# A change to a kernel

A Trainium2 kernel in raw Bass. Each change is traced through the code before it is run; then its result is given, and at the end why.

## The inputs

The reference program's inputs, by name, type and shape:

~~~text
x: float32 [32, 512, 512]
ctx_1024: float32 [32, 512, 512]
L0_xattn_Wq: float32 [512, 512]
L0_xattn_bq: float32 [512]
L0_xattn_Wk: float32 [512, 512]
L0_xattn_bk: float32 [512]
L0_xattn_Wv: float32 [512, 512]
L0_xattn_bv: float32 [512]
L0_ffn_W: float32 [512, 512]
L0_ffn_b: float32 [512]
L0_ffn_lora_down: float32 [4, 100]
L0_ffn_lora_up: float32 [50, 4]
L0_ffn_down_aux: float32 [100, 512]
L0_ffn_up_aux: float32 [512, 50]
~~~

## The kernel

This version passes the check below. Lines that stand in the diff are not repeated here, as marked.

~~~python
from contextlib import ExitStack
import concourse.bass as bass
from concourse import mybir
from concourse.alu_op_type import AluOpType as ALU
F32 = mybir.dt.float32
F32R = mybir.dt.float32r
ACT = mybir.ActivationFunctionType
AX_X = mybir.AxisListType.X
P = 128
EPS = 1e-5
def xattn_ffn_kernel(nc, x, ctxT, wq, wk, wvT, wT, bq, bk, bv, b_ffn,
                     lora_downT, lora_upT, down_aux, up_auxT, out):
    B, S, D = x.shape
    NT = D // P
    assert S == D == NT * P and B % 2 == 0 and B >= 4
    DDIM, RANK = lora_downT.shape
    UDIM = up_auxT.shape[0]
    DMA = 16
    with ExitStack() as stack:
        def sb(name, shape, dt=F32):
            return stack.enter_context(nc.sbuf_tensor(name, shape, dt))
        def pair(name, shape):
            return sb(name + "_hi", shape, F32R), sb(name + "_lo", shape, F32R)
        def bank(name):
            return stack.enter_context(nc.psum_tensor(name, [P, 512], F32))
        def sem(name):
            return stack.enter_context(nc.semaphore(name))
        m_hi, m_lo = pair("m", [P, NT, D])
        wv_hi, wv_lo = pair("wv", [P, NT, D])
        wf_hi, wf_lo = pair("wf", [P, NT, D])
        ctx_hi, ctx_lo = pair("ctx", [P, NT, S])
        xnT_hi, xnT_lo = pair("xnT", [P, NT, S])
        gT_hi, gT_lo = pair("gT", [P, NT, S])
        v_hi, v_lo = pair("v", [P, NT, D])
        rowT_hi, rowT_lo = pair("rowT", [P, NT, NT, P])
        x_sb = sb("x_sb", [P, 2, NT, D])
        ctx_raw = sb("ctx_raw", [P, NT, S])
        xn = sb("xn", [P, NT, D])
        row = sb("row", [P, NT, D])
        y_sb = sb("y_sb", [P, 2, D])
# ... lines 41 to 52 stand in the diff
        bq_col = sb("bq_col", [P, NT])
        bk_col = sb("bk_col", [P, NT])
        bv_rows = sb("bv_rows", [P, D])
        b_rows = sb("b_rows", [P, D])
        u_rows = sb("u_rows", [P, D])
        g_bias = sb("g_bias", [P, NT])
        bqbk = sb("bqbk", [P, 1])
        ident = sb("ident", [P, P])
        zeros = sb("zeros", [P, P])
        minus_half = sb("minus_half", [P, 1])
        stats = sb("stats", [P, NT, 6])
        mean_var = sb("mean_var", [P, NT, 2])
        var_eps = sb("var_eps", [P, NT])
        rstd = sb("rstd", [P, NT])
        stats1 = sb("stats1", [P, NT, 6])
        mean_var1 = sb("mean_var1", [P, NT, 2])
        var_eps1 = sb("var_eps1", [P, NT])
        rstd1 = sb("rstd1", [P, NT])
        q_dot_bk = sb("q_dot_bk", [P, 2, NT])
        top = sb("top", [P, NT])
        top_r = sb("top_r", [P, NT])
        shift = sb("shift", [P, NT])
        row_sum = sb("row_sum", [P, NT])
        inv_sum = sb("inv_sum", [P, NT])
        bank_gv = [bank("bank_gv0"), bank("bank_gv1")]
        bank_s = [bank("bank_s0"), bank("bank_s1")]
        bank_af = [bank("bank_af0"), bank("bank_af1")]
        bank_t = [bank("bank_t0"), bank("bank_t1")]
        wqk_in = sem("wqk_in")
# ... lines 82 to 87 stand in the diff
        half_set = sem("half_set")
        bk_spread = sem("bk_spread")
        m_done = sem("m_done")
        m_hi_set = sem("m_hi_set")
        m_lo_set = sem("m_lo_set")
        vec_done = sem("vec_done")
        vec_set = sem("vec_set")
        t_done = sem("t_done")
        t_set = sem("t_set")
        wf_done = sem("wf_done")
        wf_sum = sem("wf_sum")
        wf_hi_set = sem("wf_hi_set")
        wf_lo_set = sem("wf_lo_set")
        wv_hi_set = sem("wv_hi_set")
        wv_lo_set = sem("wv_lo_set")
        ctx_in = sem("ctx_in")
        x_in = [sem(f"x_in{j}") for j in range(NT)]
        y_out = [sem(f"y_out{k}") for k in range(2)]
        g_done = sem("g_done")
        s_done = sem("s_done")
        v_done = sem("v_done")
        a_done = sem("a_done")
        f_done = sem("f_done")
        xnT_done = sem("xnT_done")
        pT_done = sem("pT_done")
        xn1T_done = sem("xn1T_done")
        g_hi_set, g_lo_set = sem("g_hi_set"), sem("g_lo_set")
        v_hi_set, v_lo_set = sem("v_hi_set"), sem("v_lo_set")
        xnT_hi_set, xnT_lo_set = sem("xnT_hi_set"), sem("xnT_lo_set")
        pT_hi_set, pT_lo_set = sem("pT_hi_set"), sem("pT_lo_set")
        xn1T_hi_set, xn1T_lo_set = sem("xn1T_hi_set"), sem("xn1T_lo_set")
        ctx_hi_set, ctx_lo_set = sem("ctx_hi_set"), sem("ctx_lo_set")
        stats_set = sem("stats_set")
        mean_set = sem("mean_set")
        stats_seen = sem("stats_seen")
        eps_set = sem("eps_set")
        rstd_set = sem("rstd_set")
        xn_set = sem("xn_set")
        q_dot_set = sem("q_dot_set")
        xbv_set = sem("xbv_set")
        top_set = sem("top_set")
        top_r_set = sem("top_r_set")
        shift_set = sem("shift_set")
        p_set = sem("p_set")
        inv_set = sem("inv_set")
        x1_set = sem("x1_set")
        stats1_set = sem("stats1_set")
        mean1_set = sem("mean1_set")
        eps1_set = sem("eps1_set")
        rstd1_set = sem("rstd1_set")
        xn1_set = sem("xn1_set")
        x1b_set = sem("x1b_set")
        y_set = sem("y_set")
        def count(b, j):
            return b * NT + (j + 1)
        def tile(j):
            return slice(j * P, (j + 1) * P)
        def full(t):
            return t.bitcast(F32)
        def spread(bank_):
            return bank_[:, :].rearrange("p (c q) -> p c q", c=NT)
        def every_batch(engine, step):
            step(0, 0, first=True)
            with engine.Fori(0, B // 2 - 1) as t:
# ... lines 152 to 185 stand in the diff
                        sp.dma_start(out[b - 1, tile(j), :], y_sb[:, j % 2, :]).then_inc(y_out[j % 2], DMA)
                    if not last:
                        sp.dma_start(x_sb[:, 1 - odd, j, :], x[b + 1, tile(j), :]).then_inc(x_in[j], DMA)
                if not last:
                    sp.wait_ge(ctx_lo_set, count(b, NT - 1))
                    sp.dma_start(ctx_raw[:, :, :], ctxT[b + 1].rearrange("(c p) s -> p c s", p=P)
                                 ).then_inc(ctx_in, DMA)
            every_batch(sp, step)
            for j in range(NT):
                sp.wait_ge(y_set, count(B - 1, j))
                sp.dma_start(out[B - 1, tile(j), :], y_sb[:, j % 2, :]).then_inc(y_out[j % 2], DMA)
            for k in range(2):
# ... lines 198 to 205 stand in the diff
            def hi_of_ctx(b, j):
# ... lines 207 to 223 stand in the diff
                    act.wait_ge(g_done, count(b, j))
                    act.activation(gT_hi[:, j, :], bank_gv[j % 2][:, :], ACT.Identity,
                                   bias=g_bias[:, j:j + 1]).then_inc(g_hi_set, 1)
                def hi_of_x1(j):
# ... lines 228 to 233 stand in the diff
                    hi_of_x1(0)
                    hi_of_x1(1)
                hi_of_g(2)
                if not first:
# ... lines 238 to 260 stand in the diff
                act.activation(rowT_hi[:, j, :, :], spread(bank_t[j % 2]), ACT.Identity).then_inc(xn1T_hi_set, 1)
        @block.gpsimd
        def _(pool):
            pool.memset(ident[:, :], 0.0).then_inc(ident_set, 1)
            pool.wait_ge(ident_set, 1)
            pool.affine_select(out=ident[:, :], in_=ident[:, :], compare_op=ALU.not_equal, fill=1.0, base=0,
                               pattern=[[-1, P]], channel_multiplier=1).then_inc(ident_set, 1)
            pool.memset(minus_half[:, :], -0.5).then_inc(half_set, 1)
            pool.wait_ge(half_set, 1)
            def rstd_of_x(b, j):
                pool.wait_ge(eps_set, count(b, j))
                pool.tensor_tensor(rstd[:, j:j + 1], var_eps[:, j:j + 1], minus_half[:, :], ALU.pow
                                   ).then_inc(rstd_set, 1)
            def add_bv(b, odd, j):
                pool.wait_ge(xn_set, count(b, j))
                pool.tensor_tensor(x_sb[:, odd, j, :], x_sb[:, odd, j, :], bv_rows[:, :], ALU.add
                                   ).then_inc(xbv_set, 1)
            def rows_of_x(b, odd):
                for j in range(NT):
                    rstd_of_x(b, j)
                    if j:
                        add_bv(b, odd, j - 1)
                add_bv(b, odd, NT - 1)
            pool.wait_ge(bias_in, 2 * DMA)
            rows_of_x(0, 0)
            def step(half, odd, first=False, last=False):
                b = half * 2 + odd
                def rstd_of_x1(j):
                    pool.wait_ge(eps1_set, count(b, j))
                    pool.tensor_tensor(rstd1[:, j:j + 1], var_eps1[:, j:j + 1], minus_half[:, :], ALU.pow
                                       ).then_inc(rstd1_set, 1)
                def add_b(j):
                    pool.wait_ge(xn1_set, count(b, j))
                    pool.tensor_tensor(x_sb[:, odd, j, :], x_sb[:, odd, j, :], b_rows[:, :], ALU.add
                                       ).then_inc(x1b_set, 1)
                for j in range(NT):
                    pool.wait_ge(ctx_hi_set, count(b, j))
                    pool.tensor_tensor(ctx_lo[:, j, :], ctx_raw[:, j, :], full(ctx_hi[:, j, :]), ALU.subtract
                                       ).then_inc(ctx_lo_set, 1)
                if not last:
                    rows_of_x(b + 1, 1 - odd)
                for j in range(NT):
                    rstd_of_x1(j)
                    if j:
                        add_b(j - 1)
                add_b(NT - 1)
            every_batch(pool, step)
        @block.vector
        def _(dve):
            dve.memset(zeros[:, :], 0.0).then_inc(zeros_set, 1)
# ... lines 311 to 320 stand in the diff
                dve.wait_ge(written, value)
                dve.sem_inc(stats_seen, 1)
            def stats_of_x(b, odd, j):
                dve.wait_ge(x_in[j], (b + 1) * DMA)
                dve.bn_stats(stats[:, j, :], x_sb[:, odd, j, :]).then_inc(stats_set, 1)
                aggregation_waits(stats_set, count(b, j))
                dve.bn_aggr(mean_var[:, j, :], stats[:, j, :]).then_inc(mean_set, 1)
                dve.wait_ge(mean_set, count(b, j))
                dve.tensor_scalar(var_eps[:, j:j + 1], mean_var[:, j, 1:2], EPS, None, ALU.add
                                  ).then_inc(eps_set, 1)
            def norm_of_x(b, odd, j):
                dve.wait_ge(rstd_set, count(b, j))
                dve.tensor_scalar(xn[:, j, :], x_sb[:, odd, j, :], mean_var[:, j, 0:1], rstd[:, j:j + 1],
                                  ALU.subtract, ALU.mult).then_inc(xn_set, 1)
            def q_dot_bk_of_x(b, odd, j):
                dve.wait_ge(xn_set, count(b, j))
                if j:
                    dve.wait_ge(q_dot_set, count(b, j - 1))
                elif not (isinstance(b, int) and b == 0):
                    dve.wait_ge(q_dot_set, count(b - 1, NT - 1))
                dve.tensor_tensor_reduce(dots[:, :], xn[:, j, :], u_rows[:, :], 1.0, bqbk[:, :], ALU.mult,
                                         ALU.add, q_dot_bk[:, odd, j:j + 1]).then_inc(q_dot_set, 1)
            def lo_of_x(b, j):
                dve.wait_ge(xnT_hi_set, count(b, j))
                lo_of(xnT_lo[:, :, tile(j)], spread(bank_t[1]), xnT_hi[:, :, tile(j)], xnT_lo_set)
            for j in range(NT):
                stats_of_x(0, 0, j)
# ... lines 348 to 379 stand in the diff
                    dve.wait_ge(g_hi_set, count(b, j))
                    dve.scalar_tensor_tensor(gT_lo[:, j, :], bank_gv[j % 2][:, :], g_bias[:, j:j + 1],
                                             full(gT_hi[:, j, :]), ALU.add, ALU.subtract
                                             ).then_inc(g_lo_set, 1)
# ... lines 384 to 404 stand in the diff
                    dve.wait_ge(q_dot_set, count(b, j))
                    dve.tensor_tensor(top_r[:, j:j + 1], top[:, j:j + 1], q_dot_bk[:, odd, j:j + 1], ALU.add
                                      ).then_inc(top_r_set, 1)
# ... lines 408 to 430 stand in the diff
                                             x_sb[:, odd, j, :], ALU.mult, ALU.add).then_inc(x1_set, 1)
                    dve.wait_ge(x1_set, count(b, j))
                    dve.bn_stats(stats1[:, j, :], x_sb[:, odd, j, :]).then_inc(stats1_set, 1)
                    aggregation_waits(stats1_set, count(b, j))
                    dve.bn_aggr(mean_var1[:, j, :], stats1[:, j, :]).then_inc(mean1_set, 1)
                    dve.wait_ge(mean1_set, count(b, j))
                    dve.tensor_scalar(var_eps1[:, j:j + 1], mean_var1[:, j, 1:2], EPS, None, ALU.add
                                      ).then_inc(eps1_set, 1)
# ... lines 439 to 445 stand in the diff
                dve.tensor_tensor(y_sb[:, j % 2, :], bank_af[j % 2][:, :], x_sb[:, odd, j, :], ALU.add
                                  ).then_inc(y_set, 1)
            every_batch(dve, step)
            for j in range(NT):
# ... lines 450 to 456 stand in the diff
                for c in range(NT):
                    (l_hi, l_lo), (r_hi, r_lo) = left(c), right(c)
                    pe.matmul(bank_[:, :], l_hi, r_hi, start=(c == 0), stop=False)
                    pe.matmul(bank_[:, :], l_hi, r_lo, start=False, stop=False)
                    last = pe.matmul(bank_[:, :], l_lo, r_hi, start=False, stop=(c == NT - 1))
                last.then_inc(done, 1)
            def transposes(bank_, source, done):
# ... lines 464 to 478 stand in the diff
                    pe.wait_ge(xnT_lo_set, count(b, j - 1))
                transposes(bank_t[1], xn[:, j, :], xnT_done)
            def transpose_x1(b, j):
                pe.wait_ge(xn1_set, count(b, j))
                transposes(bank_t[j % 2], row[:, j, :], xn1T_done)
            def ffn(b, j):
# ... lines 485 to 512 stand in the diff
                    if j >= 2:
# ... lines 514 to 519 stand in the diff
                            lambda c: (xnT_hi[:, c, :], xnT_lo[:, c, :]), g_done)
                def x1T(j):
                    if first:
                        return
                    if j == 0:
                        pe.wait_ge(pT_lo_set, count(b - 1, NT - 1))
                    elif j == 1:
                        pe.wait_ge(xnT_lo_set, count(b, NT - 1))
                    else:
                        pe.wait_ge(xn1T_lo_set, count(b - 1, j - 2))
                    transpose_x1(b - 1, j)
                g(0)
                g(1)
                x1T(0)
                x1T(1)
                g(2)
                x1T(2)
                x1T(3)
                g(3)
                if not first:
                    for j in range(NT):
                        if j < 2:
                            pe.wait_ge(x1_set, count(b - 1, j + 2))
# ... lines 543 to 561 stand in the diff
                        pe.wait_ge(pT_lo_set, count(b, j - 1))
                    elif not first:
# ... lines 564 to 577 stand in the diff
                    elif not first:
# ... lines 579 to 584 stand in the diff
                    pe.wait_ge(pT_lo_set, count(B - 1, NT - 1))
                elif j >= 2:
                    pe.wait_ge(xn1T_lo_set, count(B - 1, j - 2))
                transpose_x1(B - 1, j)
            for j in range(NT):
                pe.wait_ge(*((x1_set, count(B - 1, j + 2)) if j < 2 else (y_set, count(B - 1, j - 2))))
                ffn(B - 1, j)
_OUT = (32, 512, 512)
def kernel(x, ctx_1024, L0_xattn_Wq, L0_xattn_bq, L0_xattn_Wk, L0_xattn_bk, L0_xattn_Wv, L0_xattn_bv,
           L0_ffn_W, L0_ffn_b, L0_ffn_lora_down, L0_ffn_lora_up, L0_ffn_down_aux, L0_ffn_up_aux):
    import numpy as np
    import concourse.bacc as bacc
    from concourse.bass_utils import run_bass_kernel_spmd
    def column(v):
        return np.asarray(v).reshape(-1, P).T
    def rows(v):
        return np.broadcast_to(np.asarray(v), (P, v.shape[0]))
    def transposed(w):
        return np.swapaxes(np.asarray(w), -1, -2)
    layouts = {
        "x": x,
        "ctxT": transposed(ctx_1024),
        "wq": L0_xattn_Wq,
        "wk": L0_xattn_Wk,
        "wvT": transposed(L0_xattn_Wv),
        "wT": transposed(L0_ffn_W),
        "bq": column(L0_xattn_bq),
        "bk": column(L0_xattn_bk),
        "bv": rows(L0_xattn_bv),
        "b_ffn": rows(L0_ffn_b),
        "lora_downT": transposed(L0_ffn_lora_down),
        "lora_upT": transposed(L0_ffn_lora_up),
        "down_aux": L0_ffn_down_aux,
        "up_auxT": transposed(L0_ffn_up_aux),
    }
    nc = bacc.Bacc("TRN2", target_bir_lowering=False, num_devices=1)
    arrays, args = {}, []
    for name, value in layouts.items():
        a = np.ascontiguousarray(value)
        arrays[f"in_{name}"] = a
        args.append(nc.dram_tensor(f"in_{name}", a.shape, mybir.dt.from_np(a.dtype), kind="ExternalInput").ap())
    args.append(nc.dram_tensor("out_0", _OUT, F32, kind="ExternalOutput").ap())
    xattn_ffn_kernel(nc, *args)
    r = run_bass_kernel_spmd(nc, [arrays], core_ids=[0])
    return r.results[0]["out_0"]
~~~

## The check

Each version is built for the chip and then run in the instruction-level simulator with its race detector on. The run must end, and the outputs must be finite and agree with the reference within bounds. A version can fail by a data race, a semaphore race, a deadlock, NaN or inf, wrong values, a read of memory that it has not written, or a refusal by the build. The simulator fills memory that was never written with NaN and refuses most reads of bytes that still belong to an earlier tile.

## Change 1, to the kernel above

~~~diff
--- before.py
+++ after.py
@@ -41,12 +41,12 @@
         dots = sb("dots", [P, D])
         wk_raw = sb("wk_raw", [P, NT, D])
         wq_raw = x_sb[:, 1, :, :]
-        wvT_raw = ctx_raw
+        wvT_raw = sb("wvT_raw", [P, NT, D])
         wfT_raw = row
         down_sb = sb("down_sb", [DDIM, D])
         up_sb = sb("up_sb", [UDIM, D])
-        t1_sb = sb("t1_sb", [RANK, D])
-        t2_sb = sb("t2_sb", [UDIM, D])
+        t1_sb = y_sb[0:RANK, 0, :]
+        t2_sb = y_sb[0:UDIM, 1, :]
         ldT_sb = sb("ldT_sb", [DDIM, RANK])
         luT_sb = sb("luT_sb", [RANK, UDIM])
         bk_wide = sb("bk_wide", [P, NT, P])
@@ -82,6 +82,7 @@
         wv_in = sem("wv_in")
         zeros_set = sem("zeros_set")
         small_in = sem("small_in")
+        lora_in = sem("lora_in")
         wf_in = sem("wf_in")
         bias_in = sem("bias_in")
         ident_set = sem("ident_set")
@@ -152,34 +153,40 @@
                 step(t, 1)
                 step(t + 1, 0)
             step(B // 2 - 1, 1, last=True)
-        def v_phase(of_v, of_transposes):
-            of_v(0)
-            for j in range(1, NT):
+        def attention_order(of_v, of_scores, of_transposes, of_output):
+            for j in range(NT - 1):
                 of_v(j)
-                of_transposes(j - 1)
-            of_transposes(NT - 1)
+                of_scores(j)
+            of_v(NT - 1)
+            of_transposes(0)
+            of_scores(NT - 1)
+            of_transposes(1)
+            for j in range(NT):
+                of_output(j)
+                if j + 2 < NT:
+                    of_transposes(j + 2)
         block = stack.enter_context(nc.Block())
         @block.sync
         def _(sp):
             sp.dma_start(wq_raw, wq.rearrange("(c p) d -> p c d", p=P)).then_inc(wqk_in, DMA)
             sp.dma_start(wk_raw[:, :, :], wk.rearrange("(c p) d -> p c d", p=P)).then_inc(wqk_in, DMA)
+            for j in range(NT):
+                sp.dma_start(x_sb[:, 0, j, :], x[0, tile(j), :]).then_inc(x_in[j], DMA)
             sp.dma_start(bq_col[:, :], bq).then_inc(small_in, DMA)
             sp.dma_start(bk_col[:, :], bk).then_inc(small_in, DMA)
-            sp.dma_start(ldT_sb[:, :], lora_downT).then_inc(small_in, DMA)
-            sp.dma_start(luT_sb[:, :], lora_upT).then_inc(small_in, DMA)
-            sp.dma_start(down_sb[:, :], down_aux).then_inc(small_in, DMA)
-            sp.dma_start(up_sb[:, :], up_auxT).then_inc(small_in, DMA)
-            for j in range(NT):
-                sp.dma_start(x_sb[:, 0, j, :], x[0, tile(j), :]).then_inc(x_in[j], DMA)
+            sp.dma_start(ctx_raw[:, :, :], ctxT[0].rearrange("(c p) s -> p c s", p=P)).then_inc(ctx_in, DMA)
+            sp.dma_start(wvT_raw[:, :, :], wvT.rearrange("(c p) e -> p c e", p=P)).then_inc(wv_in, DMA)
             sp.dma_start(bv_rows[:, :], bv).then_inc(bias_in, DMA)
             sp.dma_start(b_rows[:, :], b_ffn).then_inc(bias_in, DMA)
-            sp.wait_ge(wv_lo_set, NT)
-            sp.dma_start(ctx_raw[:, :, :], ctxT[0].rearrange("(c p) s -> p c s", p=P)).then_inc(ctx_in, DMA)
+            sp.dma_start(ldT_sb[:, :], lora_downT).then_inc(lora_in, DMA)
+            sp.dma_start(luT_sb[:, :], lora_upT).then_inc(lora_in, DMA)
+            sp.dma_start(down_sb[:, :], down_aux).then_inc(lora_in, DMA)
+            sp.dma_start(up_sb[:, :], up_auxT).then_inc(lora_in, DMA)
+            sp.dma_start(wfT_raw[:, :, :], wT.rearrange("(c p) e -> p c e", p=P)).then_inc(wf_in, DMA)
             def step(half, odd, first=False, last=False):
                 b = half * 2 + odd
                 if first:
-                    sp.wait_ge(m_done, NT)
-                    sp.wait_ge(vec_done, 1)
+                    sp.wait_ge(vec_done, 2)
                 for j in range(NT):
                     if not first:
                         sp.wait_ge(y_set, count(b - 1, j))
@@ -198,8 +205,6 @@
                 sp.wait_ge(y_out[k], DMA * (1 + B * NT // 2))
         @block.scalar
         def _(act):
-            act.dma_start(wvT_raw[:, :, :], wvT.rearrange("(c p) e -> p c e", p=P)).then_inc(wv_in, DMA)
-            act.dma_start(wfT_raw[:, :, :], wT.rearrange("(c p) e -> p c e", p=P)).then_inc(wf_in, DMA)
             def hi_of_x(b, j):
                 act.wait_ge(xnT_done, count(b, j))
                 act.activation(xnT_hi[:, :, tile(j)], spread(bank_t[1]), ACT.Identity).then_inc(xnT_hi_set, 1)
@@ -207,17 +212,14 @@
                 if j == 0:
                     act.wait_ge(ctx_in, (b + 1) * DMA)
                 act.activation(ctx_hi[:, j, :], ctx_raw[:, j, :], ACT.Identity).then_inc(ctx_hi_set, 1)
+            for c in range(NT):
+                act.wait_ge(m_done, c + 1)
+                act.activation(m_hi[:, c, :], bank_gv[c % 2][:, :], ACT.Identity).then_inc(m_hi_set, 1)
+                hi_of_x(0, c)
             act.wait_ge(wv_in, DMA)
             for c in range(NT):
                 act.activation(wv_hi[:, c, :], wvT_raw[:, c, :], ACT.Identity).then_inc(wv_hi_set, 1)
-            for c in range(NT):
-                act.wait_ge(m_done, c + 1)
-                act.activation(m_hi[:, c, :], bank_gv[c % 2][:, :], ACT.Identity).then_inc(m_hi_set, 1)
-            for j in range(NT):
-                hi_of_x(0, j)
-            for c in range(NT):
-                act.wait_ge(wf_sum, c + 1)
-                act.activation(wf_hi[:, c, :], wfT_raw[:, c, :], ACT.Identity).then_inc(wf_hi_set, 1)
+            act.wait_ge(vec_set, 2)
             def step(half, odd, first=False, last=False):
                 b = half * 2 + odd
                 def hi_of_g(j):
@@ -228,6 +230,22 @@
                     act.wait_ge(xn1T_done, count(b - 1, j))
                     act.activation(rowT_hi[:, j, :, :], spread(bank_t[j % 2]), ACT.Identity
                                    ).then_inc(xn1T_hi_set, 1)
+                def hi_of_v(j):
+                    act.wait_ge(v_done, count(b, j))
+                    act.activation(v_hi[:, j, :], bank_gv[j % 2][:, :], ACT.Identity).then_inc(v_hi_set, 1)
+                def probabilities(j):
+                    act.wait_ge(shift_set, count(b, j))
+                    act.activation(row[:, j, :], bank_s[j % 2][:, :], ACT.Exp, bias=shift[:, j:j + 1],
+                                   accum_out=row_sum[:, j:j + 1]).then_inc(p_set, 1)
+                def hi_of_p_and_x(j):
+                    act.wait_ge(pT_done, count(b, j))
+                    act.activation(rowT_hi[:, j, :, :], spread(bank_t[0]), ACT.Identity).then_inc(pT_hi_set, 1)
+                    if not last:
+                        hi_of_x(b + 1, j)
+                if not first:
+                    act.wait_ge(s_done, count(b - 1, NT - 1))
+                for j in range(NT):
+                    hi_of_ctx(b, j)
                 hi_of_g(0)
                 hi_of_g(1)
                 if not first:
@@ -238,23 +256,11 @@
                     hi_of_x1(2)
                     hi_of_x1(3)
                 hi_of_g(3)
-                if not first:
-                    act.wait_ge(v_done, count(b - 1, NT - 1))
-                for j in range(NT):
-                    hi_of_ctx(b, j)
-                for j in range(NT):
-                    act.wait_ge(shift_set, count(b, j))
-                    act.activation(row[:, j, :], bank_s[j % 2][:, :], ACT.Exp, bias=shift[:, j:j + 1],
-                                   accum_out=row_sum[:, j:j + 1]).then_inc(p_set, 1)
-                def hi_of_v(j):
-                    act.wait_ge(v_done, count(b, j))
-                    act.activation(v_hi[:, j, :], bank_gv[j % 2][:, :], ACT.Identity).then_inc(v_hi_set, 1)
-                def hi_of_p_and_x(j):
-                    act.wait_ge(pT_done, count(b, j))
-                    act.activation(rowT_hi[:, j, :, :], spread(bank_t[0]), ACT.Identity).then_inc(pT_hi_set, 1)
-                    if not last:
-                        hi_of_x(b + 1, j)
-                v_phase(hi_of_v, hi_of_p_and_x)
+                if first:
+                    for c in range(NT):
+                        act.wait_ge(wf_sum, c + 1)
+                        act.activation(wf_hi[:, c, :], wfT_raw[:, c, :], ACT.Identity).then_inc(wf_hi_set, 1)
+                attention_order(hi_of_v, probabilities, hi_of_p_and_x, lambda j: None)
             every_batch(act, step)
             for j in range(NT):
                 act.wait_ge(xn1T_done, count(B - 1, j))
@@ -311,10 +317,6 @@
             dve.wait_ge(zeros_set, 1)
             for k in range(2):
                 dve.sem_inc(y_out[k], DMA)
-            dve.wait_ge(small_in, 6 * DMA)
-            for c in range(NT):
-                dve.tensor_scalar(bk_wide[:, c, :], zeros[:, :], bk_col[:, c:c + 1], None, ALU.add
-                                  ).then_inc(bk_spread, 1)
             def lo_of(lo, whole, hi, done):
                 dve.tensor_tensor(lo, whole, full(hi), ALU.subtract).then_inc(done, 1)
             def aggregation_waits(written, value):
@@ -348,32 +350,36 @@
                 if j:
                     norm_of_x(0, 0, j - 1)
             norm_of_x(0, 0, NT - 1)
+            dve.wait_ge(small_in, 2 * DMA)
+            for c in range(NT):
+                dve.tensor_scalar(bk_wide[:, c, :], zeros[:, :], bk_col[:, c:c + 1], None, ALU.add
+                                  ).then_inc(bk_spread, 1)
+            for c in range(NT):
+                dve.wait_ge(m_hi_set, c + 1)
+                lo_of(m_lo[:, c, :], bank_gv[c % 2][:, :], m_hi[:, c, :], m_lo_set)
+                lo_of_x(0, c)
+            dve.wait_ge(vec_done, 1)
+            dve.tensor_copy(g_bias[:, :], bank_s[1][:, 0:NT]).then_inc(vec_set, 1)
+            dve.tensor_copy(bqbk[:, :], bank_s[1][:, NT:NT + 1]).then_inc(vec_set, 1)
+            dve.wait_ge(vec_done, 2)
+            dve.tensor_copy(u_rows[:, :], bank_s[0][:, :]).then_inc(vec_set, 1)
             for c in range(NT):
                 dve.wait_ge(wv_hi_set, c + 1)
                 lo_of(wv_lo[:, c, :], wvT_raw[:, c, :], wv_hi[:, c, :], wv_lo_set)
-            for c in range(NT):
-                dve.wait_ge(m_hi_set, c + 1)
-                lo_of(m_lo[:, c, :], bank_gv[c % 2][:, :], m_hi[:, c, :], m_lo_set)
-            for j in range(NT):
-                lo_of_x(0, j)
-            dve.wait_ge(vec_done, 1)
-            dve.tensor_copy(u_rows[:, :], bank_s[0][:, :]).then_inc(vec_set, 1)
-            dve.wait_ge(vec_done, 2)
-            dve.tensor_copy(g_bias[:, :], bank_s[1][:, 0:NT]).then_inc(vec_set, 1)
-            dve.tensor_copy(bqbk[:, :], bank_s[1][:, NT:NT + 1]).then_inc(vec_set, 1)
-            dve.wait_ge(t_done, 1)
-            dve.tensor_copy(t1_sb[:, :], bank_af[0][0:RANK, :]).then_inc(t_set, 1)
-            dve.wait_ge(t_done, 2)
-            dve.tensor_copy(t2_sb[:, :], bank_af[1][0:UDIM, :]).then_inc(t_set, 1)
-            dve.wait_ge(wf_in, DMA)
-            for c in range(NT):
-                dve.wait_ge(wf_done, c + 1)
-                dve.tensor_tensor(wfT_raw[:, c, :], bank_af[c % 2][:, :], wfT_raw[:, c, :], ALU.add
-                                  ).then_inc(wf_sum, 1)
-            for c in range(NT):
-                dve.wait_ge(wf_hi_set, c + 1)
-                lo_of(wf_lo[:, c, :], wfT_raw[:, c, :], wf_hi[:, c, :], wf_lo_set)
             dve.wait_ge(vec_set, 3)
+            def lora_and_wf():
+                dve.wait_ge(t_done, 1)
+                dve.tensor_copy(t1_sb[:, :], bank_af[0][0:RANK, :]).then_inc(t_set, 1)
+                dve.wait_ge(t_done, 2)
+                dve.tensor_copy(t2_sb[:, :], bank_af[1][0:UDIM, :]).then_inc(t_set, 1)
+                dve.wait_ge(wf_in, DMA)
+                for c in range(NT):
+                    dve.wait_ge(wf_done, c + 1)
+                    dve.tensor_tensor(wfT_raw[:, c, :], bank_af[c % 2][:, :], wfT_raw[:, c, :], ALU.add
+                                      ).then_inc(wf_sum, 1)
+                for c in range(NT):
+                    dve.wait_ge(wf_hi_set, c + 1)
+                    lo_of(wf_lo[:, c, :], wfT_raw[:, c, :], wf_hi[:, c, :], wf_lo_set)
             def step(half, odd, first=False, last=False):
                 b = half * 2 + odd
                 def lo_of_g(j):
@@ -384,21 +390,14 @@
                 def lo_of_x1(j):
                     dve.wait_ge(xn1T_hi_set, count(b - 1, j))
                     lo_of(rowT_lo[:, j, :, :], spread(bank_t[j % 2]), rowT_hi[:, j, :, :], xn1T_lo_set)
-                lo_of_g(0)
-                lo_of_g(1)
-                if not first:
-                    lo_of_x1(0)
-                    lo_of_x1(1)
-                lo_of_g(2)
-                if not first:
-                    lo_of_x1(2)
-                    lo_of_x1(3)
-                lo_of_g(3)
-                for j in range(NT):
-                    if not first:
-                        y_of(half - 1 + odd, 1 - odd, b - 1, j)
-                    q_dot_bk_of_x(b, odd, j)
-                for j in range(NT):
+                def lo_of_v(j):
+                    dve.wait_ge(v_hi_set, count(b, j))
+                    lo_of(v_lo[:, j, :], bank_gv[j % 2][:, :], v_hi[:, j, :], v_lo_set)
+                    if not last:
+                        if j:
+                            norm_of_x(b + 1, 1 - odd, j - 1)
+                        stats_of_x(b + 1, 1 - odd, j)
+                def maximum(j):
                     dve.wait_ge(s_done, count(b, j))
                     dve.tensor_reduce(top[:, j:j + 1], bank_s[j % 2][:, :], AX_X, ALU.max).then_inc(top_set, 1)
                     dve.wait_ge(top_set, count(b, j))
@@ -408,23 +407,17 @@
                     dve.wait_ge(top_r_set, count(b, j))
                     dve.tensor_tensor(shift[:, j:j + 1], q_dot_bk[:, odd, j:j + 1], top_r[:, j:j + 1],
                                       ALU.subtract).then_inc(shift_set, 1)
-                    if not last:
-                        stats_of_x(b + 1, 1 - odd, j)
-                def lo_of_v(j):
-                    if not last:
+                    if j == NT - 1 and not last:
                         norm_of_x(b + 1, 1 - odd, j)
-                    dve.wait_ge(v_hi_set, count(b, j))
-                    lo_of(v_lo[:, j, :], bank_gv[j % 2][:, :], v_hi[:, j, :], v_lo_set)
                 def lo_of_p_and_x(j):
                     dve.wait_ge(pT_hi_set, count(b, j))
                     lo_of(rowT_lo[:, j, :, :], spread(bank_t[0]), rowT_hi[:, j, :, :], pT_lo_set)
                     if not last:
                         lo_of_x(b + 1, j)
-                v_phase(lo_of_v, lo_of_p_and_x)
-                dve.wait_ge(p_set, count(b, NT - 1))
-                dve.reciprocal(inv_sum[:, :], row_sum[:, :]).then_inc(inv_set, 1)
-                dve.wait_ge(inv_set, b + 1)
-                for j in range(NT):
+                def x1_and_its_norm(j):
+                    dve.wait_ge(p_set, count(b, j))
+                    dve.reciprocal(inv_sum[:, j:j + 1], row_sum[:, j:j + 1]).then_inc(inv_set, 1)
+                    dve.wait_ge(inv_set, count(b, j))
                     dve.wait_ge(a_done, count(b, j))
                     dve.wait_ge(xbv_set, count(b, j))
                     dve.scalar_tensor_tensor(x_sb[:, odd, j, :], bank_af[j % 2][:, :], inv_sum[:, j:j + 1],
@@ -439,7 +432,24 @@
                     dve.wait_ge(rstd1_set, count(b, j))
                     dve.tensor_scalar(row[:, j, :], x_sb[:, odd, j, :], mean_var1[:, j, 0:1],
                                       rstd1[:, j:j + 1], ALU.subtract, ALU.mult).then_inc(xn1_set, 1)
-            def y_of(half, odd, b, j):
+                lo_of_g(0)
+                lo_of_g(1)
+                if not first:
+                    lo_of_x1(0)
+                    lo_of_x1(1)
+                lo_of_g(2)
+                if not first:
+                    lo_of_x1(2)
+                    lo_of_x1(3)
+                lo_of_g(3)
+                if first:
+                    lora_and_wf()
+                for j in range(NT):
+                    if not first:
+                        y_of(1 - odd, b - 1, j)
+                    q_dot_bk_of_x(b, odd, j)
+                attention_order(lo_of_v, maximum, lo_of_p_and_x, x1_and_its_norm)
+            def y_of(odd, b, j):
                 dve.wait_ge(f_done, count(b, j))
                 dve.wait_ge(x1b_set, count(b, j))
                 dve.wait_ge(y_out[j % 2], (b * 2 + (1 + j // 2)) * DMA)
@@ -450,7 +460,7 @@
                 dve.wait_ge(xn1T_hi_set, count(B - 1, j))
                 lo_of(rowT_lo[:, j, :, :], spread(bank_t[j % 2]), rowT_hi[:, j, :, :], xn1T_lo_set)
             for j in range(NT):
-                y_of(B // 2 - 1, 1, B - 1, j)
+                y_of(1, B - 1, j)
         @block.tensor
         def _(pe):
             def product(bank_, left, right, done):
@@ -464,15 +474,6 @@
                 for c in range(NT):
                     last = pe.transpose(bank_[:, tile(c)], source[:, tile(c)], ident[:, :])
                 last.then_inc(done, 1)
-            pe.wait_ge(wqk_in, 2 * DMA)
-            for c in range(NT):
-                if c >= 2:
-                    pe.wait_ge(m_lo_set, c - 1)
-                for e in range(NT):
-                    last = pe.matmul(bank_gv[c % 2][:, :], wq_raw[:, e, tile(c)], wk_raw[:, e, :],
-                                     start=(e == 0), stop=(e == NT - 1))
-                last.then_inc(m_done, 1)
-            pe.wait_ge(ident_set, 2)
             def transpose_x(b, j):
                 pe.wait_ge(xn_set, count(b, j))
                 if j:
@@ -485,28 +486,36 @@
                 pe.wait_ge(xn1T_lo_set, count(b, j))
                 product(bank_af[j % 2], lambda c: (rowT_hi[:, j, c, :], rowT_lo[:, j, c, :]),
                         lambda c: (wf_hi[:, c, :], wf_lo[:, c, :]), f_done)
-            for j in range(NT):
-                transpose_x(0, j)
+            pe.wait_ge(ident_set, 2)
+            pe.wait_ge(wqk_in, 2 * DMA)
+            for c in range(NT):
+                if c >= 2:
+                    pe.wait_ge(m_lo_set, c - 1)
+                for e in range(NT):
+                    last = pe.matmul(bank_gv[c % 2][:, :], wq_raw[:, e, tile(c)], wk_raw[:, e, :],
+                                     start=(e == 0), stop=(e == NT - 1))
+                last.then_inc(m_done, 1)
+                transpose_x(0, c)
             pe.wait_ge(bk_spread, NT)
-            for e in range(NT):
-                last = pe.matmul(bank_s[0][:, :], bk_wide[:, e, :], wq_raw[:, e, :], start=(e == 0), stop=(e == NT - 1))
-            last.then_inc(vec_done, 1)
             for c in range(NT + 1):
                 for e in range(NT):
                     left = wk_raw[:, e, tile(c)] if c < NT else bk_wide[:, e, :]
                     last = pe.matmul(bank_s[1][:, c:c + 1], left, bq_col[:, e:e + 1], start=(e == 0), stop=(e == NT - 1))
             last.then_inc(vec_done, 1)
-            pe.matmul(bank_af[0][0:RANK, :], ldT_sb[:, :], down_sb[:, :], start=True, stop=True).then_inc(t_done, 1)
-            pe.wait_ge(t_set, 1)
-            pe.matmul(bank_af[1][0:UDIM, :], luT_sb[:, :], t1_sb[:, :], start=True, stop=True).then_inc(t_done, 1)
-            pe.wait_ge(t_set, 2)
-            for c in range(NT):
-                if c >= 2:
-                    pe.wait_ge(wf_sum, c - 1)
-                pe.matmul(bank_af[c % 2][:, :], t2_sb[:, tile(c)], up_sb[:, :], start=True, stop=True
-                          ).then_inc(wf_done, 1)
-            pe.wait_ge(m_lo_set, NT)
-            pe.wait_ge(vec_set, 3)
+            for e in range(NT):
+                last = pe.matmul(bank_s[0][:, :], bk_wide[:, e, :], wq_raw[:, e, :], start=(e == 0), stop=(e == NT - 1))
+            last.then_inc(vec_done, 1)
+            def lora_and_wf():
+                pe.wait_ge(lora_in, 4 * DMA)
+                pe.matmul(bank_af[0][0:RANK, :], ldT_sb[:, :], down_sb[:, :], start=True, stop=True).then_inc(t_done, 1)
+                pe.wait_ge(t_set, 1)
+                pe.matmul(bank_af[1][0:UDIM, :], luT_sb[:, :], t1_sb[:, :], start=True, stop=True).then_inc(t_done, 1)
+                pe.wait_ge(t_set, 2)
+                for c in range(NT):
+                    if c >= 2:
+                        pe.wait_ge(wf_sum, c - 1)
+                    pe.matmul(bank_af[c % 2][:, :], t2_sb[:, tile(c)], up_sb[:, :], start=True, stop=True
+                              ).then_inc(wf_done, 1)
             def step(half, odd, first=False, last=False):
                 b = half * 2 + odd
                 def g(j):
@@ -514,6 +523,8 @@
                         pe.wait_ge(g_lo_set, count(b, j - 2))
                     elif not first:
                         pe.wait_ge(v_lo_set, count(b - 1, j + 2))
+                    elif j == 0:
+                        pe.wait_ge(m_lo_set, NT)
                     if j == 0:
                         pe.wait_ge(xnT_lo_set, count(b, NT - 1))
                     product(bank_gv[j % 2], lambda c: (m_hi[:, c, tile(j)], m_lo[:, c, tile(j)]),
@@ -543,19 +554,28 @@
                         else:
                             pe.wait_ge(y_set, count(b - 1, j - 2))
                         ffn(b - 1, j)
-                pe.wait_ge(g_lo_set, count(b, NT - 1))
-                pe.wait_ge(ctx_lo_set, count(b, NT - 1))
-                for j in range(NT):
-                    if j >= 2 or not first:
-                        pe.wait_ge(p_set, b * NT + (j - 1))
+                def v(j):
+                    if j == 0:
+                        pe.wait_ge(ctx_lo_set, count(b, NT - 1))
+                        if first:
+                            pe.wait_ge(wv_lo_set, NT)
+                    if j < 2:
+                        pe.wait_ge(g_lo_set, count(b, j + 2))
+                    else:
+                        pe.wait_ge(v_lo_set, count(b, j - 2))
+                    product(bank_gv[j % 2], lambda c: (ctx_hi[:, c, tile(j)], ctx_lo[:, c, tile(j)]),
+                            lambda c: (wv_hi[:, c, :], wv_lo[:, c, :]), v_done)
+                def scores(j):
+                    if j == 0:
+                        pe.wait_ge(g_lo_set, count(b, NT - 1))
+                        if first:
+                            pe.wait_ge(vec_set, 3)
+                    if j >= 2:
+                        pe.wait_ge(p_set, count(b, j - 2))
+                    elif not first:
+                        pe.wait_ge(p_set, count(b - 1, j + 2))
                     product(bank_s[j % 2], lambda c: (gT_hi[:, c, tile(j)], gT_lo[:, c, tile(j)]),
                             lambda c: (ctx_hi[:, c, :], ctx_lo[:, c, :]), s_done)
-                if first:
-                    pe.wait_ge(wv_lo_set, NT)
-                def v(j):
-                    pe.wait_ge(*((v_lo_set, count(b, j - 2)) if j >= 2 else (g_lo_set, count(b, j + 2))))
-                    product(bank_gv[j % 2], lambda c: (ctx_hi[:, c, tile(j)], ctx_lo[:, c, tile(j)]),
-                            lambda c: (wv_hi[:, c, :], wv_lo[:, c, :]), v_done)
                 def pT_and_xT(j):
                     pe.wait_ge(p_set, count(b, j))
                     if j:
@@ -564,14 +584,16 @@
                         pe.wait_ge(xn1T_lo_set, count(b - 1, 2))
                     transposes(bank_t[0], row[:, j, :], pT_done)
                     if not last:
-                        if j == 0:
-                            pe.wait_ge(*((xnT_lo_set, count(b, 3)) if first else (xn1T_lo_set, count(b - 1, 3))))
+                        if j == 0 and first:
+                            pe.wait_ge(xnT_lo_set, NT)
+                        elif j == 0:
+                            pe.wait_ge(xn1T_lo_set, count(b - 1, 3))
                         transpose_x(b + 1, j)
-                v_phase(v, pT_and_xT)
-                if first:
-                    pe.wait_ge(wf_lo_set, NT)
-                pe.wait_ge(v_lo_set, count(b, NT - 1))
-                for j in range(NT):
+                def output(j):
+                    if j == 0:
+                        pe.wait_ge(v_lo_set, count(b, NT - 1))
+                        if first:
+                            pe.wait_ge(wf_lo_set, NT)
                     pe.wait_ge(pT_lo_set, count(b, j))
                     if j >= 2:
                         pe.wait_ge(x1_set, count(b, j - 2))
@@ -579,6 +601,9 @@
                         pe.wait_ge(y_set, count(b - 1, j + 2))
                     product(bank_af[j % 2], lambda c: (rowT_hi[:, j, c, :], rowT_lo[:, j, c, :]),
                             lambda c: (v_hi[:, c, :], v_lo[:, c, :]), a_done)
+                if first:
+                    lora_and_wf()
+                attention_order(v, scores, pT_and_xT, output)
             every_batch(pe, step)
             for j in range(NT):
                 if j == 0:
~~~

### Trace

1. Hunks in order.
- Buffers: `wvT_raw` gets its own [P, NT, D]. `t1_sb` and `t2_sb` become views of `y_sb` slots 0 and 1.
- New semaphore `lora_in`. `v_phase` becomes `attention_order`, which interleaves v, scores, transposes and output.
- SP: all loads move to its queue, the ctx load loses its `wv_lo_set` wait, and the first step waits `vec_done` 2 only.
- ACT: the m and x hi copies interleave, then wv, then `vec_set` 2. wf moves into the first step, and ctx hi moves to the step's start behind `s_done`.
- DVE: `small_in` falls to 2 DMAs, vec copies are reordered, LoRA/wf goes into step 0, and norms/stats move to `lo_of_v` and `maximum`. The reciprocal is per column; `y_of` loses an argument.
- PE: M interleaves with x transposes, vec products swap order, `lora_and_wf` moves after g, and v/scores/output waits are rewritten.

2. Space, since the limit is near. Eight pairs: 16 × 8192 = 131072. `x_sb` 16384 gives 147456. `ctx_raw`, `xn`, `row` 24576 give 172032. `y_sb` 4096 and `dots` 2048 give 178176. `wk_raw` and `wvT_raw` 16384 give 194560. `down_sb`, `up_sb` 4096 and at most 1024 for `ldT_sb`, `luT_sb` give 199680. `bk_wide` 2048, three row tensors 6144, ident and zeros 1024 give 208896. Small columns are about 0.5 KiB, so roughly 209400. The Trainium skill's SBUF page gives about 208 KiB usable, 212992 bytes. It fits.

3. Can `y_sb` be overwritten while t1 or t2 is still read? t1 is read by the product that raises `t_done` to 2, and DVE waits for 2. t2 is last read by the c = 3 product, and DVE waits `wf_done` 4. The first `y_of` is in step 1, later on DVE. Both views start at partition 0 in SBUF, and are indexed the way `wq_raw` already is.

4. Is wq overwritten early by x[1]? SP dropped `m_done`. PE now runs M, then the `bank_s[1]` products (`vec_done` 1), then the wq-reading `bank_s[0]` product (`vec_done` 2). The skill's TensorE page states that matmuls complete in program order, so 2 covers all wq reads. The next `x_in[j]` increment is also ordered after DVE's wait for 16, through `xn_set` and `transpose_x(0, 3)`.

5. Vec copies: DVE reads `bank_s[1]` after 1 and `bank_s[0]` after 2, matching PE's swapped order. `g_bias` and `bqbk` are `vec_set` 1 and 2, `u_rows` is 3. ACT needs only `g_bias` and waits 2. PE waits 3 before `scores(0)` reuses the banks.

6. Startup cycle? DVE does stats and norms (Pool supplies rstd), then `bk_wide` after `small_in` 32, exactly two loads. PE c = 0: M, then `transpose_x(0, 0)`. ACT copies m hi then x hi; DVE m lo then x lo. At c = 2 PE waits `m_lo_set` 1, which DVE gives without needing later PE work; `bank_t[1]` at c is held by `xnT_lo_set` c. The chain advances. wv follows on ACT after m; DVE reaches it after both vec waits, which PE satisfies alone.

7. `g(0)` in step 0: `elif j == 0: pe.wait_ge(m_lo_set, NT)` frees both gv banks and publishes m; `xnT_lo_set` 4 covers x.

8. `lora_and_wf`: PE reaches it after g(3), DVE after `lo_of_g(3)`, ACT after `hi_of_g(3)`. `lora_in` 64 equals four loads. PE c = 2 waits `wf_sum` 1, DVE supplies it, ACT then gives `wf_hi_set`. No cycle. `wfT_raw` is `row`: could Exp overwrite it before `wf_lo` reads it? `probabilities(0)` waits `shift_set` 1, issued on DVE behind the four `wf_lo` operations and several dependent waits. VectorE is a strict FIFO, and a held semaphore chain follows those reads, so the Exp comes later.

9. Attention order, a middle batch b. PE: v0 s0 v1 s1 v2 s2 v3 T0 s3 T1 o0 T2 o1 T3 o2 o3. v0 and v1 wait `g_lo_set` for g2 and g3; v2 and v3 wait v_lo 0 and 1. s0, s1 wait p_set of (b−1, 2) and (b−1, 3); s2, s3 wait p 0 and 1. The Exp itself waits on the maximum, so both readers of the bank are finished. s2 needs p 0: ACT runs v0, p0, and DVE v0, max0, all before anything of s2.

10. x of b+1: DVE runs stats0 at v0, norm0/stats1 at v1, norm1/stats2, norm2/stats3, norm3 after max3. Pool runs rstd0, rstd1, add0, rstd2, add1, rstd3, add2, add3. norm0 needs rstd0 only, and rstd1 needs stats1, which follows norm0. T0 needs xn 0, T3 needs xn 3 after max3, and s3 precedes T1 on PE. No cycle. Old xn has had its last reads: `q_dot_bk_of_x(b, j)` on DVE, confirmed by `q_dot_set`, and the transposes, confirmed by `xnT_hi_set`.

11. Output against transposes: o0 waits pT_lo 0. DVE runs T0, max3, T1, x1(0), T2, x1(1), T3, x1(2), x1(3). x1(0) needs o0, issued before T2 on PE; x1(1) needs o1, issued before T3. o2 waits `x1_set` 0. Pool's rstd1(0) comes after add3, which needs norm3, already before x1(0). x1(0) writes `row[:, 0, :]` after `a_done`, itself after T0 on PE.

12. Per-column reciprocal: `inv_set` rises four a batch and waits `count(b, j)`, after `p_set` for j. It agrees.

13. ctx reuse: `s_done(b-1, 3)` follows v(b−1, 3) on PE, so it covers every read of ctx hi and lo; Pool's read of ctx hi was behind `ctx_lo_set`, which v(0) waited. The next `ctx_raw` load still waits `ctx_lo_set(b, 3)`. The first ctx load no longer aliases wv, so the dropped wait is closed by the separate buffer. `scores` has no ctx wait, but v(0) precedes it with `ctx_lo_set`.

14. First and last trips: T0 first waits `xnT_lo_set` NT for `bank_t[1]`; o0 first waits `wf_lo_set` NT, freeing `bank_af`. With `last`, DVE skips norms, ACT skips x hi, Pool skips rows, PE skips x transposes. `y_of(1 - odd, b - 1, j)` selects the earlier parity; the tail uses 1 for batch B−1, odd. SP waits `y_set(b-1, j)`, raised before DVE's attention part, so x[b+1] arrives without a cycle.

15. Weighing: no fault found. The riskiest new access is the Exp into `row` over `wfT_raw` in step 0, closed by `act.wait_ge(shift_set, count(b, j))` with DVE's `lora_and_wf()` ahead of `maximum`. Next is the x[1] load over wq, closed by `sp.wait_ge(vec_done, 2)`. The printed lines forecast a pass.

Verdict before the run: it passes the check (chance of passing: 86 in 100).

### Result

The version passed the check.

## Why change 1 passed

A near version failed with a data race:

~~~text
RaceCondition: Single-core race (core 0)
WRITE(x_sb) without proper synchronization with prior op READ(x_sb) which is PE instruction #53, but this WRITE is only synchronized with PE instructions through #52. The current op is SDMA packets on HWDGE queue of SP (qSPDynamicHW) engines 0,1,2,3,4,5,6,7,8,9,10,11,12,13,14,15 (#17 on engine 0).
Prior Instruction I-1785 :  PE Matmult out=[dt.float32@bank_s0_set:[[512, 128], [1, 512]]] in=[dt.float32@x_sb_set+2048:[[4096, 128], [1, 512]], dt.float32@bk_wide_set:[[512, 128], [1, 128]]] start_tensor_calc=True stop_tensor_calc=False tile_size=(128, 128) tile_position=(0, 0) 
[cut]
~~~

From that version to this one:

~~~diff
--- before.py
+++ after.py
@@ -187,6 +187,5 @@
                 b = half * 2 + odd
                 if first:
-                    sp.wait_ge(m_done, NT)
-                    sp.wait_ge(vec_done, 1)
+                    sp.wait_ge(vec_done, 2)
                 for j in range(NT):
                     if not first:
~~~

The easiest place to break is the load of x[1] into `x_sb[:, 1, j, :]`, because `wq_raw = x_sb[:, 1, :, :]`. Change 1 swaps the two vector products on PE. The `bank_s[1]` products, which do not read wq, now raise `vec_done` to 1. The `bank_s[0]` product, with `wq_raw[:, e, :]` as an operand, raises it to 2. The line that keeps the load safe is `sp.wait_ge(vec_done, 2)`.

The near version kept `sp.wait_ge(m_done, NT)` and `sp.wait_ge(vec_done, 1)`. Before the change 1 was enough, since the wq product came first. After the swap it covers 16 M matmuls, 16 transposes and 20 `bank_s[1]` matmuls, which is 52 PE instructions. The message says exactly that: synchronized "through #52", prior read #53, a matmul into `bank_s0_set` reading `x_sb_set+2048`. Element 2048 is the start of slot 1, and `start_tensor_calc=True` marks e = 0.

The deciding rule is in the code and the message: a reuse wait must name the increment of the last reader, or a later one that covers that read. Dropping `m_done` costs nothing. The M matmuls precede the vector products on PE, and the Trainium skill's TensorE page says matmuls complete in program order. Overwriting wq early on a chip was not run.

The trace in hindsight. Step 4 decided it: it names the alias, the swapped order and why 2 covers all wq reads, and the near version's message confirms that reasoning. Step 15 ranked this load second, behind the Exp into `row`; step 8 closes that access by DVE queue order and `shift_set`. The recounts agree: 208896 bytes before the small columns, `wf_done` 4, `lora_in` 64, and the PE and DVE orders in steps 9 to 11. The result settles the space doubt of step 2 for this build. The pass shows nothing about a chip.

To carry over. When a change swaps two producers that raise one counting semaphore, recheck each wait on its values, above all a DMA that reuses an aliased buffer: the value must be at least the one raised by the last reader of those bytes, unless another wait covers that read.
